# A change to a kernel

A Trainium2 kernel in raw Bass. Each change is traced through the code before it is run; then its result is given, and at the end why.

## The inputs

From the reference program:

~~~python
kernel_name = 'mk_xattn_seq_d4_seqx_r8_403a2b'
~~~

The reference program's inputs, by name, type and shape:

~~~text
x: float32 [4, 256, 256]
ctx_1024: float32 [4, 256, 128]
pos_1xS: int32 [1, 256]
mask_BxS2_bk0: bool [4, 256]
mask_BxS_ik0: int32 [4, 256]
L0_xattn_ln_q_g: float32 [256]
L0_xattn_ln_q_b: float32 [256]
L0_xattn_Wq: float32 [256, 1024]
L0_xattn_Wkv: float32 [128, 2048]
L0_xattn_Wo: float32 [1024, 256]
L0_xattn_attn_gate: float32 [1]
L0_xattn_ln_ff_g: float32 [256]
L0_xattn_ln_ff_b: float32 [256]
L0_xattn_W1: float32 [256, 1024]
L0_xattn_W2: float32 [1024, 256]
L0_xattn_ff_gate: float32 [1]
L1_xattn_ln_in_w: float32 [256]
L1_xattn_ln_post_attn_w: float32 [256]
L1_xattn_ln_post_cross_w: float32 [256]
L1_xattn_v_qkv: float32 [256, 768]
L1_xattn_l_qkv: float32 [256, 768]
L1_xattn_v_dense: float32 [256, 256]
L1_xattn_l_dense: float32 [256, 256]
L1_xattn_cq_w: float32 [256, 128]
L1_xattn_ckv_w: float32 [128, 256]
L1_xattn_cdense_w: float32 [128, 256]
L1_xattn_v_gate: float32 [256, 688]
L1_xattn_v_up: float32 [256, 688]
L1_xattn_v_down: float32 [688, 256]
L1_xattn_l_gate: float32 [256, 688]
L1_xattn_l_up: float32 [256, 688]
L1_xattn_l_down: float32 [688, 256]
L2_xattn_W_mem: float32 [256, 128]
L2_xattn_W_gate: float32 [256, 512]
L2_xattn_b_gate: float32 [256]
L2_xattn_norm_w: float32 [256]
L3_xattn_ln_q_g: float32 [256]
L3_xattn_ln_q_b: float32 [256]
L3_xattn_Wq: float32 [256, 1024]
L3_xattn_Wkv: float32 [128, 2048]
L3_xattn_Wo: float32 [1024, 256]
L3_xattn_attn_gate: float32 [1]
L3_xattn_ln_ff_g: float32 [256]
L3_xattn_ln_ff_b: float32 [256]
L3_xattn_W1: float32 [256, 1024]
L3_xattn_W2: float32 [1024, 256]
L3_xattn_ff_gate: float32 [1]
~~~

## The kernel

This version passes the check below. Parts that the changes do not touch are left out, as marked.

~~~python
from contextlib import ExitStack
import numpy as np
import concourse.bass as bass
from concourse import mybir
F32 = mybir.dt.float32
F32R = mybir.dt.float32r
I32 = mybir.dt.int32
U8 = mybir.dt.uint8
ALU = mybir.AluOpType
ACT = mybir.ActivationFunctionType
AX_X = mybir.AxisListType.X
P = 128
B, T, D = 4, 256, 256
TT, KD = T // P, D // P
DC = 128
SLOTS = 2
ITERS = B // SLOTS
H = 16
XD, INNER = 64, 1024
KI = INNER // P
FF = 1024
SD = D // H
CD = DC // H
MLP = 688
MT = -(-MLP // P)
# ... lines 26 to 30 left out
PROBS, PTS, SMALL, MASKED = 4, 8, 8, 2
LAG_T, LAG_O = 3, 5
PHASES = {0: "x", 1: "self", 2: "cross", 3: "mem", 4: "x"}
def schedule():
    order = []
    def each(kind, phase, n=1):
# ... lines 37 to 46 stand in the diff
                order.append(("probs", phase, *items[i - 1]))
            if 0 <= i - LAG_T < len(items):
                order.append(("probsT", phase, *items[i - LAG_T]))
# ... lines 50 to 112 stand in the diff
def head_of(phase, i):
    kind = PHASES[phase]
# ... lines 115 to 118 left out
    return i
def values_bank(phase, s, b):
# ... lines 121 to 130 stand in the diff
        key = (kind, phase, s, i)
        if kind == "values":
# ... lines 133 to 139 stand in the diff
        if kind != "values":
            filled_before[unit[key][0]] += 1
            fills[key] = filled_before[unit[key][0]]
    nth, seen = {}, {}
    for step in order:
        seen[step[0]] = seen.get(step[0], 0) + 1
        nth[step] = seen[step[0]]
    with ExitStack() as ctx:
        top = [-(-nc.sbuf_base // 64) * 64]
        def place(name, shape, dtype=F32, at=None):
            size = int(np.prod(shape[1:])) * (1 if dtype == U8 else 4)
            offset = top[0] if at is None else at
            if at is None:
                top[0] += -(-size // 64) * 64
                assert top[0] <= nc.sbuf_usable_end, (name, top[0])
            tensor = nc.alloc_sbuf_tensor_at(name, list(shape), dtype, offset=offset)
            return tensor.ap() if hasattr(tensor, "ap") else tensor
# ... lines 157 to 161 left out
        KB = 1024
# ... lines 163 to 166 left out
        w_1 = place("w_1", [P, KD, FF], at=w_ff)
        w_2 = place("w_2", [P, KI, D], at=w_ff + KD * FF * 4)
# ... lines 169 to 173 left out
        w_ckv = place("w_ckv", [P, 2 * DC])
        w_cdense = place("w_cdense", [P, D])
        w_gate = place("w_gate", [P, 2 * KD, D])
        w_memT = place("w_memT", [P, D])
        ident = place("ident", [P, P])
        causal = place("causal", [P, 2 * P])
        iota = place("iota", [P, TT])
        gains = place("gains", [P, 22])
        rot = place("rot", [P, TT, 2, 2, SD])
# ... lines 183 to 190 stand in the diff
        x, h, hT, ctxT, kmem, vmem = [], [], [], [], [], []
        qT, kT, v, g_act, qs, ks, qc, kc, vs, vc, sg, acts, slot_at = ([] for _ in range(13))
        for s in range(SLOTS):
# ... lines 194 to 204 left out
            g_act.append(place(f"g_act{s}", [P, KI, T], at=big))
# ... lines 206 to 212 stand in the diff
            acts.append(place(f"acts{s}", [P, 2, MT, T], at=big + 6 * KB))
        ctx_in_sb = [h[s] for s in range(SLOTS)]
        masked = place("masked", [P, MASKED, TT, T])
        probs_at = region(PROBS * TT * T * 4)
        probs = place("probs", [P, PROBS, TT, T], at=probs_at)
        probsT_at = region(PTS * 2 * T * 4)
        probsT = place("probsT", [P, PTS, 2 * T], at=probsT_at)
# ... lines 220 to 226 left out
        q_tmp = place("q_tmp", [P, 2, H, 4, SD], at=probsT_at)
# ... lines 228 to 244 stand in the diff
        mz = [place(f"mz{s}", [P, TT, D], at=qT_at[s] + 2 * KB) for s in range(SLOTS)]
        mg = [place(f"mg{s}", [P, TT, D], at=qT_at[s] + 4 * KB) for s in range(SLOTS)]
        bank = [ctx.enter_context(nc.psum_tensor(f"bank{i}", [P, 512], F32)) for i in range(8)]
        def sem(name):
            return ctx.enter_context(nc.semaphore(name))
# ... lines 250 to 255 left out
        h_ready = sem("h_ready")
        var_ready = sem("var_ready")
        rstd_ready = sem("rstd_ready")
        stack_ready = sem("stack_ready")
# ... lines 260 to 293 stand in the diff
        def wait_filled(eng, key):
            eng.wait_ge(filled[unit[key][0]], fills[key])
# ... lines 296 to 298 left out
        def wait_free(pe, key):
# ... lines 300 to 306 stand in the diff
            return nth[("scores", phase, s, hd)] - 1
        def by_no():
            return {head_no(p_, s_, i_): (p_, s_, i_) for k_, p_, s_, i_ in order if k_ == "scores"}
# ... lines 310 to 315 stand in the diff
            def load_attention(layer, done):
                sp.dma_start(w_kv[:, :], xw[layer]["Wkv"]).then_inc(done, 16)
                sp.dma_start(w_q[:, :, :], xw[layer]["Wq"].rearrange("(k p) n -> p k n", p=P)).then_inc(done, 16)
                sp.dma_start(w_o[:, :, :], xw[layer]["Wo"].rearrange("(k p) n -> p k n", p=P)).then_inc(done, 16)
            def load_ff(layer, done):
                sp.dma_start(w_1[:, :, :], xw[layer]["W1"].rearrange("(k p) n -> p k n", p=P)).then_inc(done, 16)
                sp.dma_start(w_2[:, :, :], xw[layer]["W2"].rearrange("(k p) n -> p k n", p=P)).then_inc(done, 16)
            def load_mlp(done):
                for n, w in enumerate(("v_gate", "l_gate", "v_up", "l_up")):
                    sp.dma_start(w_gu[:, n, :, :], l1[w].rearrange("(k p) n -> p k n", p=P)).then_inc(done, 16)
                for n, w in enumerate(("v_down", "l_down")):
                    full = (MT - 1) * P
# ... lines 328 to 358 stand in the diff
                load_mlp(mlp_loaded)
                wait_filled(sp, ("down", 5, SLOTS - 1, 0))
                load_ff(3, ff3_loaded)
# ... lines 362 to 397 stand in the diff
                    before = n - RINGS["scores"][1]
# ... lines 399 to 514 left out
            with pe.Fori(0, ITERS) as it:
                for step in order:
# ... lines 517 to 521 left out
                    elif kind == "values":
# ... lines 523 to 529 stand in the diff
                            wait_drained(pe, ("down", 5, s, 0))
                            src = x[s]
# ... lines 532 to 559 left out
                    elif kind == "ff1":
# ... lines 561 to 570 stand in the diff
                        for u in range(4):
                            wait_drained(pe, ("ff1", phase, s, u))
# ... lines 573 to 584 left out
                    elif kind == "stackT":
                        if phase == 1:
# ... lines 587 to 592 left out
                            else:
                                tiles = [k_tmp[:, buf, 8 * (u - 2) + 2 * j:8 * (u - 2) + 2 * j + 2, :, :, :] for j in range(4)]
                        else:
                            t, which = i % TT, i // TT
# ... lines 597 to 605 stand in the diff
                            wait_drained(pe, ("O", 1, s, g))
                        products(step, [(wide(t), [(hT[s][:, e, g, tok(t)], w_dense[:, e, g, :])
                                                   for e in range(2) for g in range(2)]) for t in range(TT)])
                    elif kind == "ckv":
                        products(step, [(wide(t), [(ctxT[s][:, tok(t)], w_ckv[:, :])]) for t in range(TT)])
                    elif kind == "cq":
                        wait_drained(pe, ("hT", 2, s, 0))
                        products(step, [(tok(t), [(hT[s][:, 0, k, tok(t)], w_cq[:, k, :]) for k in range(KD)])
# ... lines 614 to 625 left out
                    elif kind == "down":
                        pe.wait_ge(acts_ready, nth[("gateup", 5, s, MT - 1)])
                        rows = [slice(0, P if m < MT - 1 else MLAST) for m in range(MT)]
                        products(step, [(wide(t), [(acts[s][rows[m], e, m, tok(t)], w_down[rows[m], e, m, :])
# ... lines 630 to 635 stand in the diff
                    elif kind == "mgate":
                        wait_drained(pe, ("mctxT", 3, s, 0))
# ... lines 638 to 642 left out
        def _(act):
            def copy(dst, src, scale=1.0):
                return nc.scalar.activation(dst, src, ACT.Copy, scale=scale)
            def by_k(w):
                return w.rearrange("(k p) n -> p k n", p=P)
# ... lines 648 to 655 stand in the diff
                act.dma_start(w_dense[:, e, :, :], by_k(l1[w])).then_inc(l1_loaded, 16)
            act.dma_start(w_cq[:, :, :], by_k(l1["cq_w"])).then_inc(l1_loaded, 16)
            act.dma_start(w_ckv[:, :], l1["ckv_w"]).then_inc(l1_loaded, 16)
            act.dma_start(w_cdense[:, :], l1["cdense_w"]).then_inc(l1_loaded, 16)
            act.wait_ge(params_loaded, 16 * PARAM_DMAS)
            nc.scalar.activation(gates[:, :], gates_raw[:, :], ACT.Tanh).then_inc(setup_act, 1)
# ... lines 662 to 668 stand in the diff
                    if kind == "ctxT":
# ... lines 670 to 675 stand in the diff
                        copy(kT[s][:, 2 * i:2 * i + 2, :], src[:, :].rearrange("p (k t) -> p k t", k=2)).then_inc(free, 1)
                    elif kind == "qproj":
                        copy(qT[s][:, 2 * i:2 * i + 2, :], src[:, :].rearrange("p (k t) -> p k t", k=2),
                             -float(XD) ** -0.5).then_inc(free, 1)
                    elif kind == "ff1":
                        nc.scalar.activation(g_act[s][:, 2 * i:2 * i + 2, :], src[:, :].rearrange("p (k t) -> p k t", k=2),
# ... lines 682 to 688 stand in the diff
                        copy(pairs[:, :, 3 * SD:4 * SD], halves[:, :, 1, :]).then_inc(free, 1)
# ... lines 690 to 722 left out
                    elif kind == "probsT":
                        n, cols = head_no(phase, s, i), 3 * P if PHASES[phase] == "self" else 2 * T
                        if n >= PTS:
                            p_, s_, i_ = head_at[n - PTS]
                            act.wait_ge(values_done, nth[("values", p_, s_, i_ // min(4, heads_of(p_)))])
                        wait_filled(act, step)
# ... lines 729 to 735 stand in the diff
        def _(pool):
            nc.gpsimd.memset(half[:, :], -0.5).then_inc(setup_pool, 1)
            pool.wait_ge(setup_pool, 1)
            with pool.Fori(0, ITERS) as it:
                for step in order:
                    kind, phase, s, i = step
                    if kind in ("norm", "fuse"):
                        pool.wait_ge(var_ready, root_no[step])
# ... lines 744 to 751 stand in the diff
        def _(dve):
            steps = [0]
            def then(ins):
                steps[0] += 1
                ins.then_inc(dve_step, 1)
                dve.wait_ge(dve_step, steps[0])
# ... lines 758 to 768 left out
            setup_then(ts(pos_n[:, :], pos_f[:, :], 0.0, float(T - 1), ALU.max, ALU.min))
# ... lines 770 to 781 stand in the diff
                for t in range(TT):
# ... lines 783 to 791 left out
            def statistics(s, src):
                for t in range(TT):
                    last = nc.vector.bn_stats(stats[:, s, t, :], src[:, t, :])
# ... lines 795 to 801 stand in the diff
                tt(expert[:, :, 0, 0:T - 1], eq[:, :, 0:T - 1], eq[:, :, 1:T], ALU.mult)
                then(nc.vector.memset(expert[:, :, 0, T - 1:T], 0.0))
                then(ts(expert[:, :, 1, :], expert[:, :, 0, :], -1.0, 1.0, ALU.mult, ALU.add))
                for step in order:
                    kind, phase, s, i = step
                    what = PHASES.get(phase)
# ... lines 808 to 817 stand in the diff
                        rms = phase in (1, 2, 5)
                        statistics(s, x[s])
                        root(s, step, rms)
                        for t in range(TT):
                            if rms:
                                last = ts(h[s][:, t, :], x[s][:, t, :], rstd[:, s, t:t + 1], None, ALU.mult)
                            else:
# ... lines 825 to 848 stand in the diff
                        if n >= SMALL:
# ... lines 850 to 909 left out
                    elif kind == "rotary":
# ... lines 911 to 935 left out
                        tt(k_tmp[:, buf, :, :, 1, :], k2, k_tmp[:, buf, :, :, 0, :], ALU.subtract).then_inc(stack_ready, 1)
# ... lines 937 to 955 stand in the diff
                                vals = both[:, t, 1, :, :].rearrange("p (a c) d -> p a c d", c=4)
                                last = copy(heads[:, :, c, CD * c:CD * c + CD], vals[:, :, c, :])
                        last.then_inc(drained[unit[ckv][0]], 1)
# ... lines 959 to 973 stand in the diff
                        ins = tt(sg[s][rows, i, :], src[rows, T:2 * T], sg[s][rows, i, :], ALU.mult)
                        ins.then_inc(free, 1)
# ... lines 976 to 978 left out
                        last.then_inc(acts_ready, 1)
# ... lines 980 to 1004 stand in the diff
    causal[:, P:] = np.triu(np.full((P, P), NEG, f), 1)
# ... lines 1006 to 1009 left out
    rot = np.concatenate([rows * f(-float(SD) ** -0.5), rows], -1).astype(f)
    iota = np.arange(T, dtype=f).reshape(TT, P).T.copy()
    return {"ident": np.eye(P, dtype=f), "causal": causal, "iota": iota, "rot": rot}
def kernel(**inputs):
# ... lines 1014 to 1017 left out
    def feed(name, a):
        a = np.ascontiguousarray(a)
        arrays[name] = a
        return nc.dram_tensor(name, a.shape, mybir.dt.from_np(a.dtype), kind="ExternalInput").ap()
    x = feed("x", inputs["x"])
    ctx = feed("ctx", inputs["ctx_1024"])
    pos = feed("pos", inputs["pos_1xS"])
    media = feed("media_mask", inputs["mask_BxS2_bk0"])
# ... lines 1026 to 1034 stand in the diff
~~~

## The check

Each version is built for the chip and then run in the instruction-level simulator with its race detector on. The run must end, and the outputs must be finite and agree with the reference within bounds. A version can fail by a data race, a semaphore race, a deadlock, NaN or inf, wrong values, a read of memory that it has not written, or a refusal by the build. The simulator fills memory that was never written with NaN and refuses most reads of bytes that still belong to an earlier tile.

## Change 1, to the kernel above

~~~diff
--- before.py
+++ after.py
@@ -37,10 +37,12 @@
         for s in range(SLOTS):
             for i in range(n):
                 order.append((kind, phase, s, i))
-    def attention(phase, heads):
+    def attention(phase, heads, filler=()):
         items = [(s, h) for s in range(SLOTS) for h in range(heads)]
         batch = min(4, heads)
         for i in range(len(items) + LAG_O + batch):
+            if i == len(items):
+                order.extend(filler)
             if i < len(items):
                 order.append(("scores", phase, *items[i]))
             if 0 <= i - 1 < len(items):
@@ -50,63 +52,81 @@
             o = i - LAG_O
             if 0 <= o < len(items) and o % batch == batch - 1:
                 order.append(("values", phase, items[o][0], items[o][1] // batch))
+    def step(kind, phase, s, i=0):
+        order.append((kind, phase, s, i))
+    def run(kind, phase, s, n, first=0):
+        order.extend((kind, phase, s, i) for i in range(first, n))
+    def onward(last, last_phase, phase, filler=()):
+        step(last, last_phase, 0)
+        step("norm", phase, 0)
+        step(last, last_phase, 1)
+        order.extend(filler)
+        step("hT", phase, 0)
+        step("norm", phase, 1)
+    def feed_forward(phase):
+        run("ff1", phase, 0, 2)
+        step("hT", phase, 1)
+        run("ff1", phase, 0, 4, 2)
+        run("ff1", phase, 1, 4)
     each("ctxT", 0)
-    for phase in (0, 4):
-        if phase == 4:
-            each("norm", 1)
-            each("hT", 1)
-            tiles = [(s, t) for s in range(SLOTS) for t in range(TT)]
-            for n in range(len(tiles) + 1):
-                if n < len(tiles):
-                    order.append(("qk", 1, *tiles[n]))
-                    order.append(("v", 1, *tiles[n]))
-                    order.append(("rotary", 1, *tiles[n]))
-                if n:
-                    s, t = tiles[n - 1]
-                    order.extend(("stackT", 1, s, 4 * t + u) for u in range(4))
-            attention(1, H)
-            for s in range(SLOTS):
-                order.append(("out", 1, s, 0))
-                order.append(("norm", 2, s, 0))
-            for s in range(SLOTS):
-                order.append(("ckv", 2, s, 0))
-            for s in range(SLOTS):
-                order.append(("ksplit", 2, s, 0))
-                order.extend(("stackT", 2, s, t) for t in range(TT))
-            each("hT", 2)
-            each("cq", 2)
-            for s in range(SLOTS):
-                order.append(("qsplit", 2, s, 0))
-                order.extend(("stackT", 2, s, TT + t) for t in range(TT))
-            attention(2, H)
-            for s in range(SLOTS):
-                order.append(("out", 2, s, 0))
-                order.append(("norm", 5, s, 0))
-            each("mem", 3, 2)
-            for s in range(SLOTS):
-                order.append(("hT", 5, s, 0))
-                order.extend(("gateup", 5, s, i) for i in range(MT))
-            each("down", 5)
-            each("hT", 3)
-            attention(3, 1)
-            each("mctxT", 3)
-            each("mgate", 3)
-            each("fuse", 3)
-        each("norm", phase)
-        for s in range(SLOTS):
-            order.extend(("kproj", phase, s, i) for i in range(4))
-            order.extend(("vproj", phase, s, i) for i in range(4))
-        for s in range(SLOTS):
-            order.append(("hT", phase, s, 0))
-            order.extend(("qproj", phase, s, i) for i in range(4))
-        attention(phase, H)
-        for s in range(SLOTS):
-            order.append(("out", phase, s, 0))
-            order.append(("norm", phase + 6, s, 0))
-        for s in range(SLOTS):
-            order.append(("hT", phase + 6, s, 0))
-            order.extend(("ff1", phase + 6, s, i) for i in range(4))
-        each("ff2", phase + 6)
+    each("norm", 0)
+    for s in range(SLOTS):
+        run("kproj", 0, s, 4)
+        run("vproj", 0, s, 4)
+    for s in range(SLOTS):
+        step("hT", 0, s)
+        run("qproj", 0, s, 4)
+    attention(0, H)
+    onward("out", 0, 6, [("ckv", 2, s, 0) for s in range(SLOTS)])
+    each("ksplit", 2)
+    feed_forward(6)
+    for s in range(SLOTS):
+        run("stackT", 2, s, TT)
+    onward("ff2", 6, 1)
+    tiles = [(s, t) for s in range(SLOTS) for t in range(TT)]
+    for n in range(len(tiles) + 1):
+        if n == 1:
+            step("hT", 1, 1)
+        if n < len(tiles):
+            for kind in ("qk", "v", "rotary"):
+                step(kind, 1, *tiles[n])
+        if n:
+            s, t = tiles[n - 1]
+            run("stackT", 1, s, 4 * t + 4, 4 * t)
+    attention(1, H)
+    onward("out", 1, 2)
+    step("cq", 2, 0)
+    step("qsplit", 2, 0)
+    step("hT", 2, 1)
+    step("cq", 2, 1)
+    step("qsplit", 2, 1)
+    for s in range(SLOTS):
+        run("stackT", 2, s, 2 * TT, TT)
+    attention(2, H)
+    onward("out", 2, 5, [("mem", 3, s, i) for s in range(SLOTS) for i in range(2)])
+    run("gateup", 5, 0, 2)
+    step("hT", 5, 1)
+    run("gateup", 5, 0, MT, 2)
+    run("gateup", 5, 1, MT)
+    each("down", 5)
+    each("hT", 3)
+    attention(3, 1, [("kproj", 4, 0, i) for i in range(4)])
+    each("mctxT", 3)
+    run("vproj", 4, 0, 4)
+    each("mgate", 3)
+    step("fuse", 3, 0)
+    step("norm", 4, 0)
+    run("kproj", 4, 1, 4)
+    step("fuse", 3, 1)
+    step("norm", 4, 1)
+    run("vproj", 4, 1, 4)
+    for s in range(SLOTS):
+        step("hT", 4, s)
+        run("qproj", 4, s, 4)
+    attention(4, H)
+    onward("out", 4, 10)
+    feed_forward(10)
+    each("ff2", 10)
     return order
 RING_OF = {"scores": "scores", "probsT": "probsT"}
 NO_BANK = {"norm", "rotary", "ksplit", "qsplit", "probs", "fuse"}
@@ -121,10 +141,11 @@
     per = {"x": 1, "self": 2, "cross": 4, "mem": 1}[PHASES[phase]]
     return ("O", phase, s, b // per), b % per == 0, b % per == per - 1
 def fused_layers(
-    nc, x_in, ctx_in, pos_in, media_mask_in, expert_mask_in, xw, l1, l2, consts, out,
+    nc, x_in, ctx_in, pos_in, media_mask_in, expert_mask_in, gains_in, gates_in, fusion_rows_in, xw, l1, l2, consts, out,
 ):
     order = schedule()
     unit, used, fills, filled_before = {}, {r: 0 for r in RINGS}, {}, [0] * 8
+    others = 0
     for kind, phase, s, i in order:
         if kind in NO_BANK:
             continue
@@ -133,7 +154,10 @@
             key, opens, _ = values_bank(phase, s, i)
             if not opens:
                 continue
-        ring = RING_OF.get(kind, "main")
+        ring = RING_OF.get(kind)
+        if ring is None:
+            ring = "main" if kind == "values" or others % 5 in (0, 2, 4) else "probsT"
+            others += kind != "values"
         first, banks = RINGS[ring]
         unit[key] = (first + used[ring] % banks, used[ring] // banks)
         used[ring] += 1
@@ -183,8 +207,7 @@
         half = place("half", [P, TT])
         gates = place("gates", [P, 4])
         gates_raw = place("gates_raw", [P, 4])
-        b_gate = place("b_gate", [P, D])
-        norm_w = place("norm_w", [P, D])
+        fusion_rows = place("fusion_rows", [P, 2, D])
         expert = place("expert", [P, SLOTS, 2, T])
         media = place("media", [P, SLOTS, T])
         media_raw = place("media_raw", [P, SLOTS, T], U8)
@@ -206,7 +229,7 @@
             qs.append(place(f"qs{s}", [P, 8, T], F32R, at=big))
             ks.append(place(f"ks{s}", [P, 8, T], F32R, at=big + 8 * KB))
             qc.append(place(f"qc{s}", [P, 4, T], F32R, at=big))
-            kc.append(place(f"kc{s}", [P, 4, T], F32R, at=big + 8 * KB))
+            kc.append(place(f"kc{s}", [P, 4, T], F32R))
             vs.append(place(f"vs{s}", [P, TT, H, 32], at=big + 16 * KB))
             vc.append(place(f"vc{s}", [P, TT, H, 32], at=big + 20 * KB))
             sg.append(place(f"sg{s}", [P, MT, T], at=big))
@@ -228,17 +251,14 @@
         k_tmp = place("k_tmp", [P, 2, H, 2, 2, SD], at=probsT_at + 8 * KB)
         rot_a = place("rot_a", [P, 2, H, SD], at=probs_at)
         rot_b = place("rot_b", [P, 2, H, SD], at=probs_at + 2 * KB)
-        qc_tmp = place("qc_tmp", [P, TT * H, 4, CD], at=probsT_at)
-        kc_tmp = place("kc_tmp", [P, TT * H, 2, 2, CD], at=probsT_at + 4 * KB)
-        qc_raw = place("qc_raw", [P, TT * H, CD], at=probsT_at + 8 * KB)
+        qc_tmp = place("qc_tmp", [P, SLOTS, TT * H, 4, CD], at=probsT_at)
+        kc_tmp = place("kc_tmp", [P, SLOTS, TT * H, 2, 2, CD], at=probsT_at + 8 * KB)
+        qc_raw = place("qc_raw", [P, SLOTS, TT * H, CD], at=probs_at + 4 * KB)
         pos_raw = place("pos_raw", [P, T], I32, at=probsT_at)
         pos_f = place("pos_f", [P, T], at=probsT_at + KB)
         pos_n = place("pos_n", [P, T], at=probsT_at + 2 * KB)
         onehot = place("onehot", [P, TT, T], at=probsT_at + 3 * KB)
         rot_tab = place("rot_tab", [P, TT, 64], at=probsT_at + 5 * KB)
-        wmem_raw = place("wmem_raw", [P, KD, DC], at=probsT_at + 6 * KB)
-        gain_rows = place("gain_rows", [22, P], at=probsT_at + 7 * KB)
-        wgate_raw = place("wgate_raw", [P, KD, 2 * D], at=probsT_at + 8 * KB)
         expert_raw = place("expert_raw", [P, SLOTS, T], I32)
         qT_at = [slot_at[s] for s in range(SLOTS)]
         mctx = [place(f"mctx{s}", [P, TT, D], at=qT_at[s]) for s in range(SLOTS)]
@@ -260,34 +280,36 @@
         split_ready = sem("split_ready")
         silu_ready = sem("silu_ready")
         acts_ready = sem("acts_ready")
-        mgate_exp = sem("mgate_exp")
-        v_zeroed = sem("v_zeroed")
+        mgate_ready = sem("mgate_ready")
+        vs_zeroed = sem("vs_zeroed")
+        vc_zeroed = sem("vc_zeroed")
         dve_step = sem("dve_step")
-        x_loaded = sem("x_loaded")
-        ctx_loaded = sem("ctx_loaded")
-        masks_loaded = sem("masks_loaded")
+        ff0_loaded = sem("ff0_loaded")
         attn3_loaded = sem("attn3_loaded")
         mlp_loaded = sem("mlp_loaded")
         ff3_loaded = sem("ff3_loaded")
-        out_stored = sem("out_stored")
         engines_done = sem("engines_done")
         per_iteration = [s.num for s in (
             *filled, *drained, negmax_ready, exp_ready, probs_ready, values_done, h_ready, var_ready,
-            rstd_ready, stack_ready, split_ready, silu_ready, acts_ready, mgate_exp, v_zeroed, dve_step,
-            x_loaded, ctx_loaded, masks_loaded, attn3_loaded, mlp_loaded,
-            ff3_loaded, out_stored, engines_done)]
+            rstd_ready, stack_ready, split_ready, silu_ready, acts_ready, mgate_ready, vs_zeroed, vc_zeroed, dve_step,
+            ff0_loaded, attn3_loaded, mlp_loaded, ff3_loaded, engines_done)]
         assert per_iteration == list(range(per_iteration[0], per_iteration[0] + len(per_iteration)))
         iteration_open = sem("iteration_open")
+        ident_loaded = sem("ident_loaded")
+        ctx_loaded = sem("ctx_loaded")
+        x_loaded = sem("x_loaded")
+        masks_loaded = sem("masks_loaded")
         attn0_loaded = sem("attn0_loaded")
-        ff0_loaded = sem("ff0_loaded")
+        out_stored = sem("out_stored")
         l1_loaded = sem("l1_loaded")
         params_loaded = sem("params_loaded")
+        late_loaded = sem("late_loaded")
         setup_pe = sem("setup_pe")
         setup_dve = sem("setup_dve")
         setup_act = sem("setup_act")
         setup_pool = sem("setup_pool")
         setup_step = sem("setup_step")
-        ATTN_DMAS, FF_DMAS, MLP_DMAS, L1_DMAS, PARAM_DMAS = 3, 2, 4 + 2 * 2, 7, 7 + 11 + 4 + 2
+        ATTN_DMAS, FF_DMAS, MLP_DMAS, L1_DMAS, PARAM_DMAS, LATE_DMAS = 3, 2, 4 + 2 * 2, 7, 5, 4
         GAIN = {0: 0, 6: 4, 4: 8, 10: 12, 1: 16, 5: 18, 2: 20}
         def bank_of(key):
             return bank[unit[key][0]]
@@ -300,7 +322,7 @@
             b, n = unit[key]
             if n:
                 pe.wait_ge(drained[b], n)
-        unit_kinds_act = {"ctxT", "kproj", "qproj", "ff1", "v", "stackT", "mem", "gateup", "mctxT"}
+        unit_kinds_act = {"ctxT", "kproj", "vproj", "qproj", "ff1", "v", "stackT", "mem", "gateup", "mctxT"}
         def heads_of(phase):
             return 1 if PHASES[phase] == "mem" else H
         def head_no(phase, s, hd):
@@ -310,6 +332,7 @@
         head_at = by_no()
         split_no = {step: n + 1 for n, step in enumerate(st for st in order if st[0] in ("ksplit", "qsplit"))}
         root_no = {step: n + 1 for n, step in enumerate(st for st in order if st[0] in ("norm", "fuse"))}
+        SETUP_BANK = 0
         block = ctx.enter_context(nc.Block())
         @block.sync
         def _(sp):
@@ -328,31 +351,30 @@
                     sp.dma_start(w_down[:, n, 0:MT - 1, :],
                                  l1[w][0:full, :].rearrange("(k p) n -> p k n", p=P)).then_inc(done, 16)
                     sp.dma_start(w_down[0:MLAST, n, MT - 1, :], l1[w][full:MLP, :]).then_inc(done, 16)
-            sp.dma_start(ident[:, :], consts["ident"]).then_inc(params_loaded, 16)
-            sp.dma_start(causal[:, :], consts["causal"]).then_inc(params_loaded, 16)
+            def load_ctx(first):
+                for s in range(SLOTS):
+                    sp.dma_start(ctx_in_sb[s][:, :, 0:DC],
+                                 ctx_in[first + s].rearrange("(t p) d -> p t d", p=P)).then_inc(ctx_loaded, 16)
+            def load_x(first):
+                for s in range(SLOTS):
+                    sp.dma_start(x[s][:, :, :], x_in[first + s].rearrange("(t p) d -> p t d", p=P)).then_inc(x_loaded, 16)
+                for s in range(SLOTS):
+                    sp.dma_start(media_raw[:, s, :], media_mask_in[first + s].partition_broadcast(P)).then_inc(masks_loaded, 16)
+                    sp.dma_start(expert_raw[:, s, :], expert_mask_in[first + s].partition_broadcast(P)).then_inc(masks_loaded, 16)
+            sp.dma_start(ident[:, :], consts["ident"]).then_inc(ident_loaded, 16)
+            load_ctx(0)
+            sp.dma_start(pos_raw[:, :], pos_in.partition_broadcast(P).rearrange("p a t -> p (a t)")).then_inc(params_loaded, 16)
             sp.dma_start(iota[:, :], consts["iota"]).then_inc(params_loaded, 16)
             sp.dma_start(rot_tab[:, :, :], consts["rot"].rearrange("(k p) n -> p k n", p=P)).then_inc(params_loaded, 16)
-            sp.dma_start(pos_raw[:, :], pos_in.partition_broadcast(P).rearrange("p a t -> p (a t)")).then_inc(params_loaded, 16)
-            sp.dma_start(wmem_raw[:, :, :], l2["W_mem"].rearrange("(k p) n -> p k n", p=P)).then_inc(params_loaded, 16)
-            sp.dma_start(wgate_raw[:, :, :], l2["W_gate"].rearrange("(k p) n -> p k n", p=P)).then_inc(params_loaded, 16)
-            for n, g in enumerate((xw[0]["ln_q_g"], xw[0]["ln_q_b"], xw[0]["ln_ff_g"], xw[0]["ln_ff_b"],
-                                   xw[3]["ln_q_g"], xw[3]["ln_q_b"], xw[3]["ln_ff_g"], xw[3]["ln_ff_b"],
-                                   l1["ln_in_w"], l1["ln_post_attn_w"], l1["ln_post_cross_w"])):
-                sp.dma_start(gain_rows[2 * n:2 * n + 2, :], g.rearrange("(k p) -> k p", p=P)).then_inc(params_loaded, 16)
-            for n, g in enumerate((xw[0]["attn_gate"], xw[0]["ff_gate"], xw[3]["attn_gate"], xw[3]["ff_gate"])):
-                sp.dma_start(gates_raw[:, n:n + 1], g.partition_broadcast(P)).then_inc(params_loaded, 16)
-            sp.dma_start(b_gate[:, :], l2["b_gate"].partition_broadcast(P)).then_inc(params_loaded, 16)
-            sp.dma_start(norm_w[:, :], l2["norm_w"].partition_broadcast(P)).then_inc(params_loaded, 16)
+            sp.dma_start(gains[:, :], gains_in).then_inc(params_loaded, 16)
+            sp.dma_start(gates_raw[:, :], gates_in.partition_broadcast(P)).then_inc(params_loaded, 16)
+            load_x(0)
+            sp.dma_start(causal[:, :], consts["causal"]).then_inc(late_loaded, 16)
+            sp.dma_start(w_memT[:, :], l2["W_mem"]).then_inc(late_loaded, 16)
+            sp.dma_start(w_gate[:, :, :], l2["W_gate"].rearrange("(k p) n -> p k n", p=P)).then_inc(late_loaded, 16)
+            sp.dma_start(fusion_rows[:, :, :], fusion_rows_in.partition_broadcast(P)).then_inc(late_loaded, 16)
             with sp.Fori(0, ITERS) as it:
-                for s in range(SLOTS):
-                    sp.dma_start(ctx_in_sb[s][:, :, 0:DC],
-                                 ctx_in[it * SLOTS + s].rearrange("(t p) d -> p t d", p=P)).then_inc(ctx_loaded, 16)
-                for s in range(SLOTS):
-                    sp.dma_start(x[s][:, :, :],
-                                 x_in[it * SLOTS + s].rearrange("(t p) d -> p t d", p=P)).then_inc(x_loaded, 16)
-                for s in range(SLOTS):
-                    sp.dma_start(media_raw[:, s, :], media_mask_in[it * SLOTS + s].partition_broadcast(P)).then_inc(masks_loaded, 16)
-                    sp.dma_start(expert_raw[:, s, :], expert_mask_in[it * SLOTS + s].partition_broadcast(P)).then_inc(masks_loaded, 16)
+                load_ff(0, ff0_loaded)
                 wait_filled(sp, ("out", 0, SLOTS - 1, 0))
                 load_attention(3, attn3_loaded)
                 wait_filled(sp, ("ff2", 6, SLOTS - 1, 0))
@@ -362,36 +384,30 @@
                 wait_filled(sp, ("out", 4, SLOTS - 1, 0))
                 load_attention(0, attn0_loaded)
                 wait_filled(sp, ("ff2", 10, SLOTS - 1, 0))
-                load_ff(0, ff0_loaded)
+                load_ctx(it * -SLOTS + (ITERS - 1) * SLOTS)
                 for s in range(SLOTS):
                     wait_drained(sp, ("ff2", 10, s, 0))
                     sp.dma_start(out[it * SLOTS + s].rearrange("(t p) d -> p t d", p=P), x[s][:, :, :]).then_inc(out_stored, 16)
-                sp.wait_ge(out_stored, 16 * SLOTS)
                 sp.wait_ge(engines_done, 4)
                 sp.sem_clear(range(per_iteration[0], per_iteration[-1] + 1))
                 sp.sem_inc(iteration_open, 1)
+                sp.wait_ge(out_stored, it * (16 * SLOTS) + 16 * SLOTS)
+                load_x(it * -SLOTS + (ITERS - 1) * SLOTS)
             sp.wait_ge(attn0_loaded, 16 * ATTN_DMAS * (ITERS + 1))
-            sp.wait_ge(ff0_loaded, 16 * FF_DMAS * (ITERS + 1))
+            sp.wait_ge(ctx_loaded, 16 * SLOTS * (ITERS + 1))
+            sp.wait_ge(x_loaded, 16 * SLOTS * (ITERS + 1))
+            sp.wait_ge(masks_loaded, 32 * SLOTS * (ITERS + 1))
         @block.tensor
         def _(pe):
             mm, tr = nc.tensor.matmul, nc.tensor.transpose
-            pe.wait_ge(params_loaded, 16 * PARAM_DMAS)
-            tr(bank[5][:, 0:22], gain_rows[:, :], ident[0:22, 0:22])
-            for k in range(KD):
-                tr(bank[5][:, 128 + 128 * k:256 + 128 * k], wmem_raw[:, k, :], ident[:, :])
-            for f in range(2 * KD):
-                for k in range(KD):
-                    last = tr(bank[3 + f // 2][:, D * (f % 2) + P * k:D * (f % 2) + P * k + P],
-                              wgate_raw[:, k, P * f:P * f + P], ident[:, :])
-            last.then_inc(setup_pe, 1)
             pe.wait_ge(setup_dve, 1)
             for t in range(TT):
                 for k in range(TT):
-                    last = mm(bank[6][:, 64 * t:64 * t + 64], onehot[:, k, t * P:(t + 1) * P], rot_tab[:, k, :],
+                    last = mm(bank[SETUP_BANK][:, 64 * t:64 * t + 64], onehot[:, k, t * P:(t + 1) * P], rot_tab[:, k, :],
                               start=(k == 0), stop=(k == TT - 1))
             last.then_inc(setup_pe, 1)
+            pe.wait_ge(ident_loaded, 16)
             pe.wait_ge(setup_dve, 2)
-            pe.wait_ge(setup_act, 1)
             def scores(phase, s, hd):
                 key, n = ("scores", phase, s, hd), head_no(phase, s, hd)
                 if n >= RINGS["scores"][1]:
@@ -523,7 +539,7 @@
                         values(phase, s, i)
                     elif kind == "ctxT":
                         if s == 0:
-                            pe.wait_ge(ctx_loaded, 16 * SLOTS)
+                            pe.wait_ge(ctx_loaded, it * (16 * SLOTS) + 16 * SLOTS)
                         turn(step, [ctx_in_sb[s][:, t, 0:DC] for t in range(TT)])
                     elif kind == "hT":
                         if phase == 3:
@@ -561,10 +577,7 @@
                         if i == 0:
                             wait_drained(pe, ("hT", phase, s, 0))
                             if s == 0:
-                                if phase == 6:
-                                    pe.wait_ge(ff0_loaded, it * (16 * FF_DMAS) + 16 * FF_DMAS)
-                                else:
-                                    pe.wait_ge(ff3_loaded, 16 * FF_DMAS)
+                                pe.wait_ge(ff0_loaded if phase == 6 else ff3_loaded, 16 * FF_DMAS)
                         products(step, [(wide(n), [(w_1[:, k, tok(2 * i + n)], hT[s][:, 0, k, :]) for k in range(KD)])
                                         for n in range(2)])
                     elif kind == "ff2":
@@ -597,9 +610,9 @@
                             if t == 0:
                                 pe.wait_ge(split_ready, split_no[("ksplit", "qsplit")[which], 2, s, 0])
                             if which == 0:
-                                tiles = [kc_tmp[:, H * t + 4 * j:H * t + 4 * j + 4, :, :, :] for j in range(4)]
+                                tiles = [kc_tmp[:, s, H * t + 4 * j:H * t + 4 * j + 4, :, :, :] for j in range(4)]
                             else:
-                                tiles = [qc_tmp[:, H * t + 4 * j:H * t + 4 * j + 4, :, :] for j in range(4)]
+                                tiles = [qc_tmp[:, s, H * t + 4 * j:H * t + 4 * j + 4, :, :] for j in range(4)]
                         turn(step, tiles)
                     elif kind == "out" and phase == 1:
                         for g in range(2):
@@ -630,6 +643,8 @@
                                                    for m in range(MT) for e in range(2)]) for t in range(TT)])
                     elif kind == "mem":
                         if i == 0:
+                            if s == 0:
+                                pe.wait_ge(late_loaded, 16 * LATE_DMAS)
                             products(step, [(wide(k), [(w_memT[:, tok(k)], ctxT[s][:, :])]) for k in range(KD)])
                         else:
                             products(step, [(wide(t), [(ctxT[s][:, tok(t)], w_memT[:, :])]) for t in range(TT)])
@@ -648,8 +663,6 @@
             act.dma_start(w_kv[:, :], xw[0]["Wkv"]).then_inc(attn0_loaded, 16)
             act.dma_start(w_q[:, :, :], by_k(xw[0]["Wq"])).then_inc(attn0_loaded, 16)
             act.dma_start(w_o[:, :, :], by_k(xw[0]["Wo"])).then_inc(attn0_loaded, 16)
-            act.dma_start(w_1[:, :, :], by_k(xw[0]["W1"])).then_inc(ff0_loaded, 16)
-            act.dma_start(w_2[:, :, :], by_k(xw[0]["W2"])).then_inc(ff0_loaded, 16)
             for e, w in enumerate(("v_qkv", "l_qkv")):
                 act.dma_start(w_qkv[:, e, :, :], by_k(l1[w])).then_inc(l1_loaded, 16)
             for e, w in enumerate(("v_dense", "l_dense")):
@@ -662,7 +675,7 @@
             with act.Fori(0, ITERS) as it:
                 for step in order:
                     kind, phase, s, i = step
-                    if kind in unit_kinds_act or (kind == "hT" and phase == 3):
+                    if kind in unit_kinds_act or (kind == "hT" and phase not in (1, 5)):
                         wait_filled(act, step)
                         src = bank_of(step)
                         free = drained[unit[step][0]]
@@ -670,6 +683,16 @@
                         copy(ctxT[s][:, :], src[:, 0:T]).then_inc(free, 1)
                     elif kind == "hT" and phase == 3:
                         copy(hT[s][:, 0, :, :], src[:, :].rearrange("p (k t) -> p k t", k=KD)).then_inc(free, 1)
+                    elif kind == "hT" and phase not in (1, 5):
+                        for k in range(KD):
+                            c, cols = GAIN[phase] + k, slice(k * T, (k + 1) * T)
+                            bias = 0.0 if phase == 2 else gains[:, c + KD:c + KD + 1]
+                            last = nc.scalar.activation(hT[s][:, 0, k, :], src[:, cols], ACT.Identity,
+                                                        bias=bias, scale=gains[:, c:c + 1])
+                        last.then_inc(free, 1)
+                    elif kind == "vproj":
+                        t, c = i // 2, i % 2
+                        copy(v[s][:, t, 512 * c:512 * c + 512], src[:, :]).then_inc(free, 1)
                     elif kind == "mctxT":
                         copy(hT[s][:, 1, :, :], src[:, :].rearrange("p (k t) -> p k t", k=KD)).then_inc(free, 1)
                     elif kind == "kproj":
@@ -682,7 +705,7 @@
                                              ACT.Gelu).then_inc(free, 1)
                     elif kind == "v":
                         if i == 0:
-                            act.wait_ge(v_zeroed, 2 * s + 1)
+                            act.wait_ge(vs_zeroed, s + 1)
                         pairs = vs[s][:, i, :, :].rearrange("p (j c) d -> p j (c d)", c=2)
                         halves = src[:, 0:D].rearrange("p (j c d) -> p j c d", c=2, d=SD)
                         copy(pairs[:, :, 0:SD], halves[:, :, 0, :])
@@ -729,7 +752,7 @@
                         copy(probsT[:, n % PTS, 0:cols], bank_of(step)[:, 0:cols]).then_inc(drained[unit[step][0]], 1)
                     elif kind == "mgate":
                         wait_drained(act, step)
-                        nc.scalar.activation(mg[s][:, :, :], mz[s][:, :, :], ACT.Exp, scale=-1.0).then_inc(mgate_exp, 1)
+                        nc.scalar.activation(mg[s][:, :, :], mz[s][:, :, :], ACT.Sigmoid).then_inc(mgate_ready, 1)
                 act.drain().then_inc(engines_done, 1)
                 act.wait_ge(iteration_open, it + 1)
         @block.gpsimd
@@ -744,8 +767,8 @@
                         nc.gpsimd.tensor_tensor(rstd[:, s, :], ms[:, s, :], half[:, :], ALU.pow).then_inc(rstd_ready, 1)
                     elif kind == "values" and phase == 0 and i == 3:
                         pool.wait_ge(values_done, nth[step])
-                        nc.gpsimd.memset(vs[s][:, :, :, :], 0.0).then_inc(v_zeroed, 1)
-                        nc.gpsimd.memset(vc[s][:, :, :, :], 0.0).then_inc(v_zeroed, 1)
+                        nc.gpsimd.memset(vc[s][:, :, :, :], 0.0).then_inc(vc_zeroed, 1)
+                        nc.gpsimd.memset(vs[s][:, :, :, :], 0.0).then_inc(vs_zeroed, 1)
                 pool.drain().then_inc(engines_done, 1)
                 pool.wait_ge(iteration_open, it + 1)
         @block.vector
@@ -770,12 +793,8 @@
             for k in range(TT):
                 last = ts(onehot[:, k, :], pos_n[:, :], iota[:, k:k + 1], None, ALU.is_equal)
             last.then_inc(setup_dve, 1)
-            dve.wait_ge(setup_pe, 2)
-            for f in range(2):
-                copy(w_gate[:, 2 * f:2 * f + 2, :], bank[3 + f][:, :].rearrange("p (k d) -> p k d", k=2))
-            copy(gains[:, :], bank[5][:, 0:22])
-            copy(w_memT[:, :], bank[5][:, 128:384])
-            copy(rot[:, :, :, :, :].rearrange("p t a b d -> p (t a b d)"), bank[6][:, 0:128]).then_inc(setup_dve, 1)
+            dve.wait_ge(setup_pe, 1)
+            copy(rot[:, :, :, :, :].rearrange("p t a b d -> p (t a b d)"), bank[SETUP_BANK][:, 0:128]).then_inc(setup_dve, 1)
             dve.wait_ge(setup_dve, 2)
             dve.wait_ge(setup_act, 1)
             def root(s, step, mean_square):
@@ -795,7 +814,7 @@
                 then(last)
             BEFORE_NORM = {1: ("ff2", 6), 2: ("out", 1), 5: ("out", 2), 6: ("out", 0), 10: ("out", 4)}
             with dve.Fori(0, ITERS) as it:
-                dve.wait_ge(masks_loaded, 16 * 2 * SLOTS)
+                dve.wait_ge(masks_loaded, it * (32 * SLOTS) + 32 * SLOTS)
                 ts(media[:, :, :], media_raw[:, :, :], 0.0, NEG, ALU.is_equal, ALU.mult)
                 eq = masked[:, 0, :, :]
                 then(ts(eq, expert_raw[:, :, :], 1.0, None, ALU.is_equal))
@@ -808,10 +827,12 @@
                     if kind in ("out", "vproj", "hT", "qk", "ff2", "gateup", "down", "ckv", "cq", "mgate") and phase != 3 or kind == "mgate":
                         src = bank_of(step)
                         free = drained[unit[step][0]]
+                    if kind == "qk" and s == 0 and i == 0:
+                        dve.wait_ge(late_loaded, 16 * LATE_DMAS)
                     if kind == "norm":
                         if phase == 0:
                             if s == 0:
-                                dve.wait_ge(x_loaded, 16 * SLOTS)
+                                dve.wait_ge(x_loaded, it * (16 * SLOTS) + 16 * SLOTS)
                             wait_drained(dve, ("ctxT", 0, s, 0))
                         elif phase in BEFORE_NORM:
                             wait_drained(dve, (*BEFORE_NORM[phase], s, 0))
@@ -825,24 +846,14 @@
                                 last = ts(h[s][:, t, :], x[s][:, t, :], mv[:, s, t, 0:1], rstd[:, s, t:t + 1],
                                           ALU.subtract, ALU.mult)
                         last.then_inc(h_ready, 1)
-                    elif kind == "hT" and phase != 3:
+                    elif kind == "hT" and phase in (1, 5):
                         wait_filled(dve, step)
                         for k in range(KD):
                             c, cols = GAIN[phase] + k, slice(k * T, (k + 1) * T)
-                            if phase in (1, 5):
-                                for e in range(2):
-                                    last = stt(out=hT[s][:, e, k, :], in0=src[:, cols], scalar=gains[:, c:c + 1],
-                                               in1=expert[:, s, e, :], op0=ALU.mult, op1=ALU.mult)
-                            elif phase == 2:
-                                last = ts(hT[s][:, 0, k, :], src[:, cols], gains[:, c:c + 1], None, ALU.mult)
-                            else:
-                                last = ts(hT[s][:, 0, k, :], src[:, cols], gains[:, c:c + 1],
-                                          gains[:, c + KD:c + KD + 1], ALU.mult, ALU.add)
+                            for e in range(2):
+                                last = stt(out=hT[s][:, e, k, :], in0=src[:, cols], scalar=gains[:, c:c + 1],
+                                           in1=expert[:, s, e, :], op0=ALU.mult, op1=ALU.mult)
                         last.then_inc(free, 1)
-                    elif kind == "vproj":
-                        wait_filled(dve, step)
-                        t, c = i // 2, i % 2
-                        copy(v[s][:, t, 512 * c:512 * c + 512], src[:, :]).then_inc(free, 1)
                     elif kind == "scores":
                         n = head_no(phase, s, i)
                         wait_filled(dve, step)
@@ -937,19 +948,17 @@
                     elif kind == "ksplit":
                         ckv = ("ckv", 2, s, 0)
                         wait_filled(dve, ckv)
-                        if s:
-                            wait_filled(dve, ("stackT", 2, s - 1, TT - 1))
                         both = bank_of(ckv)[:, :].rearrange("p (t w h d) -> p t w h d", t=TT, w=2, h=H)
                         for t in range(TT):
                             k2 = both[:, t, 0, :, :].unsqueeze(2).to_broadcast([P, H, 2, CD])
-                            last = copy(kc_tmp[:, H * t:H * t + H, :, 0, :].bitcast(F32R), k2)
+                            last = copy(kc_tmp[:, s, H * t:H * t + H, :, 0, :].bitcast(F32R), k2)
                         then(last)
                         for t in range(TT):
                             k2 = both[:, t, 0, :, :].unsqueeze(2).to_broadcast([P, H, 2, CD])
-                            last = tt(kc_tmp[:, H * t:H * t + H, :, 1, :], k2,
-                                      kc_tmp[:, H * t:H * t + H, :, 0, :], ALU.subtract)
+                            last = tt(kc_tmp[:, s, H * t:H * t + H, :, 1, :], k2,
+                                      kc_tmp[:, s, H * t:H * t + H, :, 0, :], ALU.subtract)
                         last.then_inc(split_ready, 1)
-                        dve.wait_ge(v_zeroed, 2 * s + 2)
+                        dve.wait_ge(vc_zeroed, s + 1)
                         for c in range(4):
                             for t in range(TT):
                                 heads = vc[s][:, t, :, :].rearrange("p (a c) d -> p a c d", c=4)
@@ -959,15 +968,13 @@
                     elif kind == "qsplit":
                         cq = ("cq", 2, s, 0)
                         wait_filled(dve, cq)
-                        if s:
-                            wait_filled(dve, ("stackT", 2, s - 1, 2 * TT - 1))
                         flat = bank_of(cq)[:, 0:TT * DC].rearrange("p (h d) -> p h d", d=CD)
-                        ins = ts(qc_raw, flat, float(CD) ** -0.5, None, ALU.mult)
+                        ins = ts(qc_raw[:, s, :, :], flat, float(CD) ** -0.5, None, ALU.mult)
                         ins.then_inc(drained[unit[cq][0]], 1)
                         wait_drained(dve, cq)
-                        q2 = qc_raw[:, :, :].unsqueeze(2).to_broadcast([P, TT * H, 2, CD])
-                        then(copy(qc_tmp[:, :, 0:2, :].bitcast(F32R), q2))
-                        tt(qc_tmp[:, :, 2:4, :], q2, qc_tmp[:, :, 0:2, :], ALU.subtract).then_inc(split_ready, 1)
+                        q2 = qc_raw[:, s, :, :].unsqueeze(2).to_broadcast([P, TT * H, 2, CD])
+                        then(copy(qc_tmp[:, s, :, 0:2, :].bitcast(F32R), q2))
+                        tt(qc_tmp[:, s, :, 2:4, :], q2, qc_tmp[:, s, :, 0:2, :], ALU.subtract).then_inc(split_ready, 1)
                     elif kind == "gateup":
                         rows = slice(0, P if i < MT - 1 else MLAST)
                         dve.wait_ge(silu_ready, nth[step])
@@ -980,25 +987,25 @@
                     elif kind == "mgate":
                         wait_filled(dve, step)
                         tt(mz[s][:, :, :], src[:, :].rearrange("p (t d) -> p t d", t=TT),
-                           b_gate[:, :].unsqueeze(1).to_broadcast([P, TT, D]), ALU.add).then_inc(free, 1)
+                           fusion_rows[:, 0:1, :].to_broadcast([P, TT, D]), ALU.add).then_inc(free, 1)
                     elif kind == "fuse":
-                        dve.wait_ge(mgate_exp, s + 1)
-                        then(ts(mg[s], mg[s], 1.0, None, ALU.add))
-                        then(nc.vector.reciprocal(mg[s], mg[s]))
+                        dve.wait_ge(mgate_ready, s + 1)
                         then(tt(mg[s], mg[s], mctx[s], ALU.mult))
                         then(tt(x[s], x[s], mg[s], ALU.add))
                         statistics(s, x[s])
                         root(s, step, True)
                         for t in range(TT):
                             last = stt(out=x[s][:, t, :], in0=x[s][:, t, :], scalar=rstd[:, s, t:t + 1],
-                                       in1=norm_w[:, :], op0=ALU.mult, op1=ALU.mult)
+                                       in1=fusion_rows[:, 1, :], op0=ALU.mult, op1=ALU.mult)
                         then(last)
                 dve.drain().then_inc(engines_done, 1)
                 dve.wait_ge(iteration_open, it + 1)
-_X = ["ln_q_g", "ln_q_b", "Wq", "Wkv", "Wo", "attn_gate", "ln_ff_g", "ln_ff_b", "W1", "W2", "ff_gate"]
-_L1 = ["ln_in_w", "ln_post_attn_w", "ln_post_cross_w", "v_qkv", "l_qkv", "v_dense", "l_dense", "cq_w", "ckv_w",
-       "cdense_w", "v_gate", "v_up", "v_down", "l_gate", "l_up", "l_down"]
-_L2 = ["W_mem", "W_gate", "b_gate", "norm_w"]
+_X = ["Wq", "Wkv", "Wo", "W1", "W2"]
+_L1 = ["v_qkv", "l_qkv", "v_dense", "l_dense", "cq_w", "ckv_w", "cdense_w", "v_gate", "v_up", "v_down", "l_gate",
+       "l_up", "l_down"]
+_GAINS = [f"L{n}_xattn_{g}" for n in (0, 3) for g in ("ln_q_g", "ln_q_b", "ln_ff_g", "ln_ff_b")]
+_GAINS += [f"L1_xattn_{g}" for g in ("ln_in_w", "ln_post_attn_w", "ln_post_cross_w")]
+_GATES = [f"L{n}_xattn_{g}" for n in (0, 3) for g in ("attn_gate", "ff_gate")]
 def _constants():
     f = np.float32
     causal = np.zeros((P, 2 * P), f)
@@ -1026,9 +1033,13 @@
     expert = feed("expert_mask", inputs["mask_BxS_ik0"])
     xw = {n: {k: feed(f"L{n}_{k}", inputs[f"L{n}_xattn_{k}"]) for k in _X} for n in (0, 3)}
     l1 = {k: feed(f"L1_{k}", inputs[f"L1_xattn_{k}"]) for k in _L1}
-    l2 = {k: feed(f"L2_{k}", inputs[f"L2_xattn_{k}"]) for k in _L2}
+    l2 = {k: feed(f"L2_{k}", np.asarray(inputs[f"L2_xattn_{k}"]).T) for k in ("W_mem", "W_gate")}
+    columns = [np.asarray(inputs[k]).reshape(KD, P).T for k in _GAINS]
+    gains = feed("gains", np.concatenate(columns, axis=1))
+    gates = feed("gates", np.concatenate([np.asarray(inputs[k]) for k in _GATES]))
+    fusion_rows = feed("fusion_rows", np.stack([np.asarray(inputs["L2_xattn_b_gate"]), np.asarray(inputs["L2_xattn_norm_w"])]))
     consts = {k: feed(f"const_{k}", a) for k, a in _constants().items()}
     out = nc.dram_tensor("out", (B, T, D), F32, kind="ExternalOutput").ap()
-    fused_layers(nc, x, ctx, pos, media, expert, xw, l1, l2, consts, out)
+    fused_layers(nc, x, ctx, pos, media, expert, gains, gates, fusion_rows, xw, l1, l2, consts, out)
     r = _run(nc, [arrays], core_ids=[0])
     return r.results[0]["out"]
~~~

### Trace

1. Hunks in order.
- `schedule()`: new order. `ckv` and `ksplit` of phase 2 move before `ff1` 6, and `kproj`/`vproj` 4 mix with phase 3.
- Ring choice: non-value units alternate between the rings "main" and "probsT".
- Placement: `fusion_rows`, a separate `kc`, per-slot `qc_tmp`/`kc_tmp`/`qc_raw`, raw staging tiles gone.
- Semaphores: x, ctx, mask and out counters leave the cleared range, and `ff0_loaded` joins it. New are `ident_loaded`, `late_loaded`, `vs_zeroed`, `vc_zeroed`, `mgate_ready`.
- SP: prefetch of x and ctx for the other iteration. PE: setup transposes gone, setup bank 0.
- ACT takes `vproj` and most `hT`, and Sigmoid replaces Exp plus reciprocal. Pool splits its zero counter. DVE follows.
- Host: gains, gates, rows and transposed weights are packed.

2. DMA counts. `params_loaded` receives pos, iota, rot_tab, gains, gates: 5, and `PARAM_DMAS` is 5. `late_loaded` receives causal, w_memT, w_gate, fusion_rows: 4 against `LATE_DMAS` 4. Each `load_x` gives 32 on `x_loaded` and 64 on `masks_loaded`. The DVE waits are 32 then 64, and 64 then 128. The counts agree.

3. Prefetch. At it=0, `load_ctx(it * -SLOTS + (ITERS - 1) * SLOTS)` loads row 2; at it=1 it loads row 0. Does it overwrite `h` while PE reads it? SP first waits for filled `ff2` 10, s=1, which PE issues after every transpose of `h`. `load_x` follows `out_stored` at 32, then 64, and follows `engines_done`. The tail waits reach 96 for ctx, 96 for x and 192 for masks. These lines close the wrap-around.

4. Clears. The handles from `filled` to `engines_done` are created consecutively, in the listed order, so the contiguity assert holds. The clear follows four drains, and PE has waited for 32 on `ff0_loaded`. The next `load_ff(0)` is issued by SP after its own clear. The persistent counters lie outside the range.

5. Packed operands. `gains` is eleven [128,2] pieces, so 22 columns; `GAIN` 0, 4, 8, 12, 16, 18, 20 match. `gates_in` is (4,) into [P,4], and `fusion_rows_in` is (2,256) into [P,2,256]. The ACT Identity takes [P,1] scale and bias from SBUF and reads PSUM, which the Trainium skill permits. ACT waits `params_loaded` before its loop, so `gains` is ordered for ACT.

6. Overlays. `qc_tmp` is 2*32*4*8*4 = 8192 bytes, and `kc_tmp` the same at +8192: exactly the 16384 of `probsT`. `qc_raw` is 2048 at probs+4096, inside 8192. `ksplit` waits filled `ckv`, later on PE than all phase 0 `values`, so slots 4 to 7 of `probsT` are free. `rotary` 1 reuses these bytes after filled `qk`, which PE issues after `stackT` 2. The separate `kc` keeps its 4 KiB per slot clear of `ks`. It adds 8 KiB, and the left-out placements prevent a total.

7. `vc` is now filled before phases 6 and 1. `g_act` covers big+0 to 8 KiB, `qs`/`ks` 0 to 16, `vs` 16 to 20; `vc` is 20 to 24. Pool zeroes `vc` after phase 0 values, and DVE waits `vc_zeroed` s+1. Those bytes stay intact until attention 2, as far as placements are printed.

8. Banks. Can a bank be held in a cycle? `ckv` keeps its bank until `ksplit`, which DVE reaches after `norm` 6, s=1. That norm needs `out` 0, already issued on PE ahead of both `ckv`. Each reuse on the rings "main" and "probsT" waits for `drained[b]`, so sharing them overwrites no unit early. `attention(3, 1, ...)` puts `kproj` at i=2; ACT drains those copies without needing later PE work. No cycle appears.

9. Phase 4 moves. `mz` and `mg` sit at `qT_at` +2 and +4 KiB. `kproj` 4 writes `kT` and `vproj` 4 writes `v`, after `down` has read `acts`; `qproj` 4 comes after both fuses. The placement of `qT`, `kT` and `kmem` is left out, so separation is only indicated by `ks` at big+8 KiB.

10. Late constants. `causal` is guarded by the DVE wait at `qk` s=0,i=0, and `w_memT`/`w_gate` by the PE wait at `mem`. `rot_tab` reaches PE through `setup_dve`. The DVE wait on `params_loaded` is in left-out lines.

11. Weights of layer 1. ACT issues `act.dma_start(w_ckv[:, :], l1["ckv_w"]).then_inc(l1_loaded, 16)` as the sixth of seven. Who waits before the moved reader? The printed `ckv` branch is only `products(step, [... w_ckv[:, :] ...])`. In the old order `qk` 1 was the first user of layer 1 weights, and a guard there covered `ckv`. Now PE meets `("ckv", 2, s, 0)` directly after `out` 0, two phases before `qk` 1. The hunks add no `l1_loaded` wait and move none.

12. Can another chain order that read? `attn0_loaded` increments come from earlier ACT DMAs. The Trainium skill's DMA page says DMAs through one engine or queue are not ordered in completion; the ordering it gives a kernel author is the completion semaphore, at its full count. So neither `attn0_loaded` nor `setup_act` proves `w_ckv` present. The `l1_loaded` wait itself is in left-out lines. Inline guards at first use (`ff1`, `mem`) point to `qk`, while a pre-loop wait would close the question.

13. Weighing. The counters, overlays, clears and bank reuse close. The riskiest access is the PE read of `w_ckv` in iteration 0, for which no printed line provides a wait and whose old first-use guard would now come too late. If the hidden wait sits at `qk`, the detector should meet an unordered DMA write and matmul read first. The forecast is a data race, held with moderate confidence because the deciding wait is unseen.

Verdict before the run: it fails with a data race (chance of passing: 50 in 100).

### Result

The version failed with a data race.

~~~text
RaceCondition: Single-core race (core 0)
READ(w_ckv_59) without proper synchronization with prior op WRITE(w_ckv_59) that updates l1_loaded to 96, but this READ only waited on l1_loaded >= 0. The prior op is SDMA packets on HWDGE queue of Activation (qActDynamicHW) engines 0,1,2,3,4,5,6,7,8,9,10,11,12,13,14,15 (#8 on engine 0).
Prior Instruction I-2883 : ACT DMACopy out=[dt.float32@w_ckv_59_set:[[256, 128], [1, 256]]] in=[dt.float32@L1_ckv_w_set:[[256, 128], [1, 256]]] queue=qActDynamicHW mode=Copy oob_is_err=True cce_op=AluOpType.bypass single_packet=False ant_dge_precooked=True  update:S[l1_loaded]+=16
Current Instruction I-833 :  PE Matmult wait:S[bank7_drained]>=8 out=[dt.float32@bank7_set:[[512, 128], [1, 256]]] in=[dt.float32@w_ckv_59_set:[[256, 128], [1, 256]], dt.float32@ctxT0_78_set:[[256, 128], [1, 128]]] start_tensor_calc=True stop_tensor_calc=True tile_size=(128, 128) tile_position=(0, 0) 
~~~

## Trying a fix

Step 11 found this fault. Its `("ckv", 2, s, 0)` read is PE Matmult I-833, which waited on `l1_loaded` for 0; the `w_ckv` DMA I-2883 brings that count to 96. A repair must wait for all `16 * L1_DMAS` = 112 before the first `ckv`.

~~~diff
--- before.py
+++ after.py
@@ -621,4 +621,6 @@
                                                    for e in range(2) for g in range(2)]) for t in range(TT)])
                     elif kind == "ckv":
+                        if s == 0:
+                            pe.wait_ge(l1_loaded, 16 * L1_DMAS)
                         products(step, [(wide(t), [(ctxT[s][:, tok(t)], w_ckv[:, :])]) for t in range(TT)])
                     elif kind == "cq":
~~~

ACT issues seven `l1_loaded` DMAs before its loop, so 112 is reached without any work of PE, and the counter lies outside the cleared range. The wait on `s == 0` orders both `ckv` reads and the later `cq` and `out` reads on PE. No deadlock or space is added. The remaining risk is a second fault hidden behind the race, in left-out guards or placements that rest on the old order; a pass is likely. Chance of passing: 80 in 100.

The patched version passed the check.

The pass confirms that the new wait orders both `ckv` reads after all seven loads; the patched version was not run on a chip. The patch cures the fault and keeps the new schedule, but in iteration 0 `ckv` also waits for six loads that it does not read. "A repair must wait for all" is too strong: `w_ckv` on a semaphore of its own would need only 16.

## Why change 1 failed

The deciding rule is the Trainium skill's, on its DMA page: only the full count of a transfer's semaphore shows that the data has landed. With seven loads on `l1_loaded`, that is the group's full count. Before the change, `ckv` 2 followed `qk` 1, `stackT` 1 and `out` 1, so a wait likely at `qk` covered it. A chip is exposed too, since the matmul may read `w_ckv` before it lands; how often was not measured.

The trace in hindsight. The forecast was right, for the right cause, and step 11 decided it. Step 12 rightly refused `attn0_loaded` as proof. Step 1's "alternate" is loose: `others % 5 in (0, 2, 4)` sends three of every five such units to "main" and two to "probsT", and `scores` and `probsT` keep their own rings. Steps 11 and 12 rested on the unseen place of the `l1_loaded` wait; the message settles that no such wait precedes `ckv`. Steps 6, 7, 9 and 10 also leaned on left-out lines. The patched version keeps the overlays and the prefetch unchanged, so the simulator accepted them; that settles nothing for a chip.

To carry over. When a schedule change moves a unit ahead of the first user of its weight group, find a wait for the full count on that weight's DMA semaphore that is ordered before the new first reader, on its own engine or through another engine's semaphore; a wait that stands at the old first user no longer covers it.
